# A change to a kernel

A Trainium2 kernel in raw Bass. Each change is traced through the code before it is run; then its result is given, and at the end why.

## The inputs

From the reference program:

~~~python
kernel_name = 'mk_seq_postln_d1_jaxref_r8_44db34'
~~~

The reference program's inputs, by name, type and shape:

~~~text
L0_attn_hidden_states: float32 [2, 1024, 512]
L0_attn_up_w: float32 [128, 512]
L0_attn_gate_w: float32 [128, 512]
L0_attn_local_point: float32 [128]
L0_attn_local_approx_output: float32 [512, 128]
L0_attn_fuse_weight: float32 [512, 128, 6]
L0_attn_discount_factor: float32 [6]
L0_attn_ffn_gate_w: float32 [1248, 512]
L0_attn_ffn_up_w: float32 [1248, 512]
L0_attn_ffn_down_w: float32 [512, 1248]
L0_ffn_c1_w: float32 [16, 512]
L0_ffn_c2_w: float32 [1792, 16]
L0_ffn_w1: float32 [1792, 512]
L0_ffn_w2t: float32 [1792, 512]
~~~

## The kernel

This version passes the check below. Parts that the changes do not touch are left out, as marked.

~~~python
from contextlib import ExitStack, contextmanager
import concourse.bass as bass
from concourse import mybir
F32 = mybir.dt.float32
F16 = mybir.dt.float16
BF16 = mybir.dt.bfloat16
I32 = mybir.dt.int32
U8 = mybir.dt.uint8
ALU = mybir.AluOpType
ACT = mybir.ActivationFunctionType
AX = mybir.AxisListType
ABSMAX = bass.bass_isa.ReduceOp.absmax
P = 128
TOKENS, H, S, G = 2048, 512, 128, 6
F1, F2, RANK, SPARSITY = 1248, 1792, 16, 32
THD, EPS = 2.5, 1e-5
KC = H // P
GT = 512
GROUPS = TOKENS // GT
TPG = GT // P
C1 = -(-F1 // P)
C2 = F2 // P
U1, U2 = C1 // 2, C2 // 2
BLOCKS = F2 // SPARSITY
COPIES = P // RANK
# ... lines 26 to 29 left out
W2_SLOT, W1_SLOT = 2 * H, 3 * H
W2_AT = 0
AUX_AT = W2_AT + C2 * W2_SLOT
# ... lines 33 to 49 stand in the diff
        self.engine, self.sem, self.base, self.n = engine, sem, 0, 0
    def did(self, instruction):
        instruction.then_inc(self.sem, 1)
        self.n += 1
    def settle(self):
        self.engine.wait_ge(self.sem, self.base + self.n)
# ... lines 56 to 63 left out
def program(nc, x, x_t, ug_t, point, discount, fuse_t, w1_all, c1_rep, c2_rep, w2_all, consts, out):
    ctx = ExitStack()
    with ctx:
        def sb(name, shape, dt):
            return ctx.enter_context(nc.sbuf_tensor(name, shape, dt))
        def sem(name):
            return ctx.enter_context(nc.semaphore(name))
        big = sb("big", [P, 2 * BIG_WORDS], F16)
        big16, big32 = big[:, :], big[:, :].bitcast(F32)
        rows = sb("rows", [P, GROUPS * TPG, H], F32)
        xs = sb("xs", [P, GROUPS * 2 * KC * GT], F16)
        work = sb("work", [P, 2 * 3072], F16)
        work32 = work[:, :].bitcast(F32)
        c2_stack = sb("c2_stack", [P, F2], BF16)
        c1_parts = sb("c1_parts", [P, 2 * KC * P], F16)
        const_sb = sb("const_sb", [P, CONST_COLS], F32)
        ident16 = sb("ident16", [P, P], F16)
        rev16 = sb("rev16", [P, SPARSITY], F16)
        winner = sb("winner", [P, GROUPS * TPG, BLOCKS], U8)
        point_sb = sb("point_sb", [P, 1], F32)
# ... lines 84 to 91 stand in the diff
        w_max, w_exp, w_scale, w_inv = sc[:, 28:30], sc[:, 30:32], sc[:, 32:34], sc[:, 34:36]
        gate_out, up_out, down_out = sc[:, 36:40], sc[:, 40:44], sc[:, 44:48]
        spare, hid_out = sc[:, 48:52], sc[:, 52:53]
        factor = sc[:, 53:53 + G]
        c1_part, c1_all, c1_exp, c1_scale, c1_inv = [sc[:, i:i + 1] for i in range(59, 64)]
# ... lines 97 to 109 stand in the diff
            at = 2 * W1_AT + k * 2 * H + part * H
            return lambda a, n: big16[:, bass.ds(s * (2 * W1_SLOT) + (at + a), n)]
        def w2_part(c, k, part):
            at = 2 * W2_AT + k * 2 * H + part * H
            return lambda a, n: big16[:, bass.ds(c * (2 * W2_SLOT) + (at + a), n)]
        def x_part16(g, part, kc, a=0, n=GT):
            return xs[:, bass.ds(g * (2 * KC * GT) + ((part * KC + kc) * GT + a), n)]
# ... lines 117 to 126 stand in the diff
        z_rest = words(a32 + H, P)
        z_hi = big16[:, a16 + 256:a16 + 384].bitcast(BF16)
        z_mid = big16[:, a16 + 384:a16 + 512].bitcast(BF16)
        z_stack = big16[:, a16 + 512:a16 + 640].bitcast(BF16)
# ... lines 131 to 133 left out
        lower16 = words(a32 + H + 1248, P // 2).bitcast(BF16)
# ... lines 135 to 139 left out
        pa, pb, pick_a, pick_b = bank("pa"), bank("pb"), bank("pick_a"), bank("pick_b")
        acc = [bank(f"acc{t}") for t in range(TPG)]
        pick_bank = [pick_a, pick_b]
        fuse_in = [sem(f"fuse_in{i}") for i in range(3)]
        vectors_in, small_in, c2_in = sem("vectors_in"), sem("small_in"), sem("c2_in")
        first_in = [sem(f"first_in{kc}") for kc in range(KC)]
        xt_in = [sem("xt_in0"), sem("xt_in1")]
        rows_in = [sem(f"rows_in{g}") for g in range(GROUPS)]
        w1_in = [sem("w1_in0"), sem("w1_in1")]
# ... lines 149 to 175 stand in the diff
        @block.sync
        def _(sp):
            for kc in range(KC):
                sp.dma_start(ug[:, kc * 2 * S:(kc + 1) * 2 * S], ug_t[:, kc * 2 * S:(kc + 1) * 2 * S]).then_inc(first_in[kc], 16)
                sp.dma_start(xt[0][:, kc * GT:(kc + 1) * GT], x_t[:, kc, 0:GT]).then_inc(first_in[kc], 16)
            def load_xt(g):
                sp.dma_start(xt[g % 2].rearrange("p (k t) -> p k t", k=KC),
                             x_t[:, :, g * GT:(g + 1) * GT]).then_inc(xt_in[g % 2], 16)
            def load_rows(g):
                sp.dma_start(rows[:, g * TPG:(g + 1) * TPG, :],
# ... lines 186 to 198 stand in the diff
                load_rows(1 + i)
                g = 2 + i
                sp.wait_ge(delta_pre_ready, g - 1)
                sp.wait_ge(xlo_ready, g - 1)
# ... lines 203 to 220 left out
        def _(pe):
# ... lines 222 to 228 left out
            def second_product(pair, j, weights, first, last, done=None, free=None):
                for t in range(TPG):
                    if free is not None:
                        pe.wait_ge(banks_added, free(t))
                    if t == 0 or free is not None:
                        apart(pe, tensor_passed)
                    for ap, wp in ((0, 0), (0, 1), (1, 0)):
                        mm = nc.tensor.matmul(acc[t][:, :], act_part(pair, j, ap, t * P, P), weights(wp)(0, H),
                                              start=(first and ap == wp), stop=(last and ap == 1))
# ... lines 238 to 268 stand in the diff
                for part in range(2):
                    for kc in range(KC):
                        mm = nc.tensor.transpose(dst[:, :].bitcast(F16)[:, part * H + kc * P:part * H + (kc + 1) * P],
                                                 x1_part[part][:, kc * P:(kc + 1) * P], ident16[:, :])
                mm.then_inc(x1t_ready, 1)
# ... lines 274 to 304 left out
            def down(g, u, kind, tile=None):
                before = g * U1 + u - 1
                for j in range(2):
# ... lines 308 to 311 left out
                    second_product(before, j, lambda part: w1_part(slot, 2, part), first, last,
                                   done=down_ready if last else None,
                                   free=(lambda t: added(1, g - 1, t)) if first else None)
                    if tile is not None:
                        if j == 0:
# ... lines 317 to 346 stand in the diff
                    c = (u - 1) * 2 + j if kind != "last" else C2 - 2 + j
                    pe.wait_ge(act_lo, N1 + before * 2 + j + 1)
                    first, last = kind == "first" and j == 0, kind == "last" and j == 1
# ... lines 350 to 404 left out
                    unit2(g, 3 * i + 2, z2(tile), none, s(tile, 0), "middle")
                    unit2(g, 3 * i + 3, s(tile, 1), none, s(tile, 2), "middle")
                    if i == 0:
                        unit2(g, 4, s(tile, 3), none, none, "middle")
# ... lines 409 to 419 left out
            for t in range(TPG):
                for j in range(2):
                    for ap, wp in ((0, 0), (0, 1), (1, 0)):
                        mm = nc.tensor.matmul(acc[t][:, :], act_part(before + GROUPS * U1, j, ap, t * P, P),
                                              w2_part(C2 - 2 + j, 1, wp)(0, H), start=False, stop=(j == 1 and ap == 1))
                mm.then_inc(sparse_ready, 1)
# ... lines 426 to 441 stand in the diff
                               scale=x_scale[:, bass.ds(g, 1)]).then_inc(xhi_ready, 1)
            def w1_high(d0, d1):
                for d in range(d0, d1):
                    s = C1 - 1 - d
                    for k in range(3):
                        if d:
# ... lines 448 to 464 stand in the diff
                    n = g * C1 + u * 2 + j
                    act.wait_ge(gate_ready, n + 1)
                    if not start:
                        act.wait_ge(act_lo, n - 1)
                    apart(act, act_passed)
                    act.activation(act32[j], pa[:, :], ACT.Silu, scale=gate_out[:, bass.ds(g, 1)]).then_inc(silu_ready, 1)
# ... lines 471 to 474 left out
                    act.activation(act_part(pair, j, 0), act32[j], ACT.Copy).then_inc(act_hi, 1)
                    if weights is not None and j == 0:
                        w2_high(weights, weights + 1)
                    if tile is not None:
                        if j == 0:
                            x1_high(tile)
# ... lines 481 to 487 stand in the diff
                act.activation(x1_part[0], rows[:, bass.ds(tile, 1), :].rearrange("p a m -> p (a m)"), ACT.Copy,
                               scale=X1_SCALE).then_inc(x1_hi, 1)
            def x1t_copy(g, t, src):
# ... lines 491 to 493 left out
                act.activation(dst[:, :, bass.ds(t * P, P)], src[:, :].bitcast(F16).rearrange("p (k t) -> p k t", k=2 * KC),
                               ACT.Copy).then_inc(x1t_copied, 1)
            def w2_high(c0, c1):
                act.wait_ge(w_scaled, 2)
                with act.Fori(c0, c1) as c:
                    for k in range(2):
                        act.wait_ge(w2_lo, c * 2 + (k + 1))
# ... lines 501 to 511 stand in the diff
                    swiglu(g, u, tile=g * TPG + u - (TPG + 1))
                swiglu(g + 1, 0)
            with act.Fori(1, U1) as u:
# ... lines 515 to 533 left out
            with act.Fori(2, GROUPS) as g:
                with act.Fori(0, U2) as u:
                    hidden(g, u)
        @block.gpsimd
# ... lines 538 to 555 stand in the diff
        @block.vector
        def _(dve):
            v = nc.vector
            steps = Steps(dve, vstep)
            step, settle = steps.did, steps.settle
            dve.sem_inc(banks_added, TPG)
            dve.sem_inc(score_used, PICKS)
            dve.sem_inc(w2_lo, 2)
            def power_scales(m, e, s, inv, signal):
                m, e, s, inv = (a.bitcast(I32) for a in (m, e, s, inv))
                step(v.tensor_scalar(e, m, 0x7F800000, None, ALU.bitwise_and))
                settle()
                step(v.tensor_scalar(e, e, float((127 - 40) << 23), float((127 + 40) << 23), ALU.max, ALU.min))
                settle()
                step(v.tensor_scalar(inv, e, float(-(TOP << 23)), None, ALU.add))
                v.tensor_scalar(s, e, -1.0, float((254 + TOP) << 23), ALU.mult, ALU.add).then_inc(signal, 1)
            def take_tile(tile, t, scalar):
                r = rows[:, bass.ds(tile, 1), :].rearrange("p a m -> p (a m)")
                v.scalar_tensor_tensor(out=r, in0=acc[t][:, :], scalar=scalar, in1=r,
                                       op0=ALU.mult, op1=ALU.add).then_inc(banks_added, 1)
# ... lines 576 to 597 stand in the diff
                v.tensor_reduce(w_part[:, col:col + 1], src[:, i * half:(i + 1) * half], axis=AX.X, op=ALU.max,
                                apply_absolute_value=True).then_inc(max_part, 1)
            def w1_low(d0, d1):
                for d in range(d0, d1):
                    s = C1 - 1 - d
                    for k in range(3):
                        dve.wait_ge(w1_hi, 3 * d + k + 1)
                        v.scalar_tensor_tensor(out=w1_part(s, k, 1)(0, H), in0=w1_raw[:, s * W1_SLOT + k * H:s * W1_SLOT + (k + 1) * H],
                                               scalar=w_scale[:, 0:1], in1=w1_part(s, k, 0)(0, H),
                                               op0=ALU.mult, op1=ALU.subtract).then_inc(w1_lo, 1)
            def scale_phase1():
                dve.wait_ge(max_ready, MAX_ORDER.index(("w", 1)) + 1)
                step(v.tensor_tensor(w_max[:, 0:1], w_all[:, 0:1], w_all[:, 1:2], ALU.max))
                settle()
                power_scales(w_max[:, 0:1], w_exp[:, 0:1], w_scale[:, 0:1], w_inv[:, 0:1], w_scaled)
            def scale_phase1_sums():
                dve.wait_ge(w_scaled, 1)
                dve.wait_ge(x_scaled, GROUPS)
                settle()
                step(v.tensor_scalar(gate_out, x_inv, w_inv[:, 0:1], None, ALU.mult))
                step(v.tensor_scalar(up_out, x_scale, w_scale[:, 0:1], 2.0 ** -59, ALU.mult, ALU.mult))
                settle()
                step(v.scalar_tensor_tensor(out=spare, in0=gate_out, scalar=2.0 ** 59, in1=gate_out, op0=ALU.mult, op1=ALU.mult))
# ... lines 621 to 682 stand in the diff
                dve.wait_ge(silu_ready, n + 1)
                v.scalar_tensor_tensor(out=act32[j], in0=pb[:, :], scalar=up_out[:, bass.ds(g, 1)], in1=act32[j],
                                       op0=ALU.mult, op1=ALU.mult).then_inc(swiglu_ready, 1)
# ... lines 686 to 722 left out
            def x1_low(tile):
                dve.wait_ge(x1_hi, tile + 1)
                v.scalar_tensor_tensor(out=x1_part[1], in0=rows[:, bass.ds(tile, 1), :].rearrange("p a m -> p (a m)"),
                                       scalar=X1_SCALE, in1=x1_part[0], op0=ALU.mult, op1=ALU.subtract).then_inc(x1_lo, 1)
            def stack_z(tile, src):
                dve.wait_ge(z_ready, tile + 1)
# ... lines 729 to 747 stand in the diff
                s = src[:, 0:PICK_COLS].rearrange("p (b j) -> p b j", j=SPARSITY)
                h = hit[b].rearrange("p (b j) -> p b j", j=SPARSITY)
# ... lines 750 to 759 left out
            def w2_low(c0, c1):
                dve.wait_ge(w_scaled, 2)
                with dve.Fori(c0, c1) as c:
                    for k in range(2):
                        dve.wait_ge(w2_hi, c * 2 + (k + 1))
# ... lines 765 to 792 stand in the diff
                swiglu(g, u, 0)
                pick(tile, 1, pick_b)
                if nxt is not None:
                    x1_low(nxt)
                pick(tile, 2, pick_a)
                swiglu(g, u, 1)
                pick(tile, 3, pick_b)
            TILE_STEPS = Z_STEPS + PICKS * PICK_STEPS
            def group1(g):
                moments(g - 1, 1)
                swiglu(g, 1, 0)
                normalise(g - 1, x1_ready)
                swiglu(g, 1, 1)
                x1_low(g * TPG - TPG)
                with steps.loop(2, U1, TILE_STEPS) as u:
                    unit1(g, u, (g - 1) * TPG + (u - 2), (g - 1) * TPG + (u - 1))
# ... lines 809 to 871 left out
def constants():
    import numpy as np
# ... lines 874 to 883 stand in the diff
           L0_ffn_c1_w, L0_ffn_c2_w, L0_ffn_w1, L0_ffn_w2t):
    import numpy as np
# ... lines 886 to 889 left out
    X = a(L0_attn_hidden_states).reshape(TOKENS, H)
# ... lines 891 to 897 left out
    down = padded(a(L0_attn_ffn_down_w), 1).T.reshape(C1, P, H).transpose(1, 0, 2)
    w1 = chunks_first(a(L0_ffn_w1)).reshape(P, C2, H)
    w2 = a(L0_ffn_w2t).reshape(C2, P, H).transpose(1, 0, 2)
    fuse = np.concatenate([a(L0_attn_local_approx_output)[:, :, None], a(L0_attn_fuse_weight)], axis=2)
# ... lines 902 to 911 left out
        "c2_rep": np.tile(a(L0_ffn_c2_w).T, (COPIES, 1)),
# ... lines 913 to 922 left out
~~~

## The check

Each version is built for the chip and then run in the instruction-level simulator with its race detector on. The run must end, and the outputs must be finite and agree with the reference within bounds. A version can fail by a data race, a semaphore race, a deadlock, NaN or inf, wrong values, a read of memory that it has not written, or a refusal by the build. The simulator fills memory that was never written with NaN and refuses most reads of bytes that still belong to an earlier tile.

## Change 1, to the kernel above

~~~diff
--- before.py
+++ after.py
@@ -33,17 +33,19 @@
 AUX_WORDS = 2048
 W1_AT = AUX_AT + AUX_WORDS
 BIG_WORDS = W1_AT + C1 * W1_SLOT
+TERMS = G + 1
+RING = 3
 XT_AT = W2_AT
 FUSE_AT = XT_AT + 2 * KC * GT
-UG_AT = FUSE_AT + (G + 1) * H
+UG_AT = FUSE_AT + (TERMS + 1) * H
 TERM_AT = UG_AT + KC * 2 * S
-DELTA_AT = TERM_AT + (G + 1) * GT
-assert DELTA_AT + 3 * GT <= AUX_AT
+assert TERM_AT + TERMS * GT <= W1_AT - W1_SLOT
 TOP = 13
 X1_SCALE = 2.0 ** 9
 HID_SCALE = 2.0 ** -17
-CONST_COLS = 6 + SPARSITY + P
-MAX_ORDER = [("x", 0), ("c1", 0), ("x", 1), ("w", 0), ("x", 2), ("w", 1), ("x", 3), ("w", 2)]
+CONST_COLS = 4 + SPARSITY + P
+MAX_ORDER = [("x", 0), ("t", 0), ("c1", 0), ("x", 1), ("t", 1), ("w", 0), ("x", 2), ("t", 2), ("w", 1), ("x", 3), ("t", 3),
+             ("w", 2)]
 LOWER = 2.0 ** 34
 class Steps:
     def __init__(self, engine, sem):
@@ -84,8 +86,9 @@
         disc_sb = sb("disc_sb", [P, G], F32)
         sc = sb("sc", [P, 64], F32)
         small = sb("small", [P, 44], F32)
-        slice_mask = [const_sb[:, i:i + 1] for i in range(6)]
-        ident32 = const_sb[:, 6 + SPARSITY:6 + SPARSITY + P]
+        z_later, z_last, c2_later, c2_last = [const_sb[:, i:i + 1] for i in range(4)]
+        rev32 = const_sb[:, 4:4 + SPARSITY]
+        ident32 = const_sb[:, 4 + SPARSITY:4 + SPARSITY + P]
         x_part, x_all = sc[:, 0:4], sc[:, 4:8]
         w_part, w_all = sc[:, 8:12], sc[:, 12:16]
         x_exp, x_scale, x_inv = sc[:, 16:20], sc[:, 20:24], sc[:, 24:28]
@@ -97,13 +100,24 @@
         stats = small[:, 0:24].rearrange("p (t s) -> p t s", t=TPG)
         mv = small[:, 24:32].rearrange("p (t s) -> p t s", t=TPG)
         ve, y, ya = small[:, 32:36], small[:, 36:40], small[:, 40:44]
+        t_part, t_all = small[:, 0:4], small[:, 4:8]
+        t_exp, t_scale, t_inv, t_in = small[:, 8:12], small[:, 12:16], small[:, 16:20], small[:, 20:24]
+        f_part, f_max, f_exp, f_scale, f_inv = small[:, 24:27], small[:, 27:28], small[:, 28:29], small[:, 29:30], small[:, 30:31]
+        fuse_scale = small[:, 31:31 + TERMS]
+        u_max, d_max, d_two, k_two, factor_max = [small[:, i:i + 1] for i in range(38, 43)]
         def words(at, n):
             return big32[:, at:at + n]
         xt = [words(XT_AT + i * KC * GT, KC * GT) for i in range(2)]
-        fuse = [words(FUSE_AT + m * H, H) for m in range(G + 1)]
+        fuse_raw = [words(FUSE_AT + (m + 1) * H, H) for m in range(TERMS)]
         ug = words(UG_AT, KC * 2 * S)
-        term = [words(TERM_AT + m * GT, GT) for m in range(G + 1)]
-        delta, keep, delta_keep = [words(DELTA_AT + i * GT, GT) for i in range(3)]
+        def fuse_part(m, part):
+            at = 2 * (FUSE_AT + m * H) + part * H
+            return big16[:, at:at + H]
+        def term_part(m, part, a=0, n=GT):
+            at = 2 * (TERM_AT + m * GT) + part * GT + a
+            return big16[:, at:at + n]
+        term = [work32[:, i * GT:(i + 1) * GT] for i in range(RING)]
+        delta, keep, delta_keep = [work32[:, (RING + i) * GT:(RING + i + 1) * GT] for i in range(3)]
         w1_raw = words(W1_AT - W1_SLOT, C1 * W1_SLOT)
         w2_raw = words(W2_AT + W2_SLOT, C2 * W2_SLOT)
         def w1_part(s, k, part):
@@ -117,10 +131,11 @@
         act32 = [work32[:, j * GT:(j + 1) * GT] for j in range(2)]
         def act_part(pair, j, part, a=0, n=GT):
             return work[:, bass.ds((pair % 2) * (4 * GT) + (4 * GT + (2 * j + part) * GT + a), n)]
-        c2_raw = work32[:, 0:F2]
-        c2_round = work[:, 2 * F2:3 * F2].bitcast(BF16)
-        assert 3 * F2 <= 6144
-        c1_raw = xs[:, (GROUPS - 1) * 2 * KC * GT:(GROUPS - 1) * 2 * KC * GT + 2 * KC * P].bitcast(F32)
+        def spare_x(g, a, n):
+            return xs[:, g * 2 * KC * GT + a:g * 2 * KC * GT + a + n]
+        c2_raw = spare_x(GROUPS - 2, 0, 2 * F2).bitcast(F32)
+        c1_raw = spare_x(GROUPS - 1, 0, 2 * KC * P).bitcast(F32)
+        c2_round = spare_x(GROUPS - 1, 2 * KC * P, F2).bitcast(BF16)
         a32 = AUX_AT
         x1_part = [big16[:, 2 * a32 + i * H:2 * a32 + (i + 1) * H] for i in range(2)]
         a16 = 2 * (a32 + H)
@@ -149,27 +164,37 @@
         w2_in = [sem("w2_in0"), sem("w2_in1")]
         out_done = sem("out_done")
         u_ready, delta_pre_ready, taylor_ready = sem("u_ready"), sem("delta_pre_ready"), sem("taylor_ready")
+        term_used = sem("term_used")
         gate_ready, up_ready, down_ready = sem("gate_ready"), sem("up_ready"), sem("down_ready")
         x1t_ready, z_ready, score_ready = sem("x1t_ready"), sem("z_ready"), sem("score_ready")
         hid_ready, sparse_ready = sem("hid_ready"), sem("sparse_ready")
-        factor_ready, fuse_scaled, u_copied, xhi_ready = sem("factor_ready"), sem("fuse_scaled"), sem("u_copied"), sem("xhi_ready")
+        factor_ready, fuse_hi, u_copied, xhi_ready = sem("factor_ready"), sem("fuse_hi"), sem("u_copied"), sem("xhi_ready")
+        term_hi, c2_cast = sem("term_hi"), sem("c2_cast")
         silu_ready, act_hi = sem("silu_ready"), sem("act_hi")
         w1_hi, w2_hi = sem("w1_hi"), sem("w2_hi")
         x1_hi, x1t_copied, c1_hi = sem("x1_hi"), sem("x1t_copied"), sem("c1_hi")
-        act_lo, max_ready = sem("act_lo"), sem("max_ready")
+        act_lo, max_ready, term_lo = sem("act_lo"), sem("max_ready"), sem("term_lo")
         vstep = sem("vstep")
         delta_ready, terms_ready, banks_added = sem("delta_ready"), sem("terms_ready"), sem("banks_added")
+        u_measured, term_scaled, fuse_scaled, fuse_lo, c2_rest = [
+            sem(n) for n in ("u_measured", "term_scaled", "fuse_scaled", "fuse_lo", "c2_rest")]
         max_part, x_scaled, w_scaled, xlo_ready = sem("max_part"), sem("x_scaled"), sem("w_scaled"), sem("xlo_ready")
         w1_lo, w2_lo, swiglu_ready = sem("w1_lo"), sem("w2_lo"), sem("swiglu_ready")
         x1_ready, x1_lo, z_stacked, score_used = sem("x1_ready"), sem("x1_lo"), sem("z_stacked"), sem("score_used")
         c1_scaled, c1_lo = sem("c1_scaled"), sem("c1_lo")
+        f_scaled, t_scaled = sem("f_scaled"), sem("t_scaled")
         c2_stacked, mask_ready, rows_out = sem("c2_stacked"), sem("mask_ready"), sem("rows_out")
-        W2_UNIT, W2_FIRST = 5, 2
-        W1_EARLY = 3
+        W2_UNIT, W2_FIRST = 6, 2
+        W1_EARLY, W1_UNIT = 4, 2
         N1 = GROUPS * C1
         def added(phase, g, t):
             return TPG * (1 + GROUPS * phase) + TPG * g + (t + 1)
         act_passed, vector_passed, tensor_passed = sem("act_passed"), sem("vector_passed"), sem("tensor_passed")
+        FUSE_LOADS = ((0, 2), (2, 4), (4, TERMS))
+        def u_bank(g):
+            return (pa, pick_a)[g % 2]
+        def delta_bank(g):
+            return (pb, pick_b)[g % 2]
         def apart(engine, passed):
             engine.sem_inc(passed, 1)
         block = ctx.enter_context(nc.Block())
@@ -186,13 +211,13 @@
                              x[g * GT:(g + 1) * GT, :].rearrange("(t p) m -> p t m", p=P)).then_inc(rows_in[g], 16)
             for dst, src in ((point_sb[:, :], point), (disc_sb[:, :], discount)):
                 sp.dma_start(dst, src).then_inc(vectors_in, 16)
-            for i, (m0, m1) in enumerate(((0, 1), (1, 4), (4, G + 1))):
-                sp.dma_start(words(FUSE_AT + m0 * H, (m1 - m0) * H), fuse_t[:, m0 * H:m1 * H]).then_inc(fuse_in[i], 16)
+            for i, (m0, m1) in enumerate(FUSE_LOADS):
+                sp.dma_start(words(FUSE_AT + (m0 + 1) * H, (m1 - m0) * H), fuse_t[:, m0 * H:m1 * H]).then_inc(fuse_in[i], 16)
+            load_xt(1)
             for dst, src in ((const_sb[:, :], consts), (c1_raw, c1_rep)):
                 sp.dma_start(dst, src).then_inc(small_in, 16)
-            load_xt(1)
+            sp.dma_start(c2_raw, c2_rep).then_inc(c2_in, 16)
             load_rows(0)
-            sp.dma_start(c2_raw, c2_rep).then_inc(c2_in, 16)
             half = C1 // 2 * W1_SLOT
             for i in range(2):
                 sp.dma_start(w1_raw[:, i * half:(i + 1) * half], w1_all[:, i * half:(i + 1) * half]).then_inc(w1_in[i], 16)
@@ -238,31 +263,39 @@
                     if done is not None:
                         mm.then_inc(done, 1)
             ug_v = ug.rearrange("p (k s) -> p k s", k=KC)
-            def phase0(g, i):
-                for dst, col, done in ((pa, 0, u_ready), (pb, S, delta_pre_ready)):
+            def up_and_delta(g):
+                if g:
+                    pe.wait_ge(xt_in[g % 2], (g + 1) // 2 * 16)
+                if g >= 2:
+                    pe.wait_ge(u_copied, g - 1)
+                    pe.wait_ge(delta_ready, g - 1)
+                for dst, col, done in ((u_bank(g), 0, u_ready), (delta_bank(g), S, delta_pre_ready)):
                     for kc in range(KC):
                         if g == 0 and col == 0:
                             pe.wait_ge(first_in[kc], 32)
-                        mm = nc.tensor.matmul(dst[:, :], ug_v[:, kc, col:col + S], xt[i][:, kc * GT:(kc + 1) * GT],
+                        mm = nc.tensor.matmul(dst[:, :], ug_v[:, kc, col:col + S], xt[g % 2][:, kc * GT:(kc + 1) * GT],
                                               start=(kc == 0), stop=(kc == KC - 1))
                     mm.then_inc(done, 1)
-                for m in range(G + 1):
-                    if m == 0:
-                        pe.wait_ge(u_copied, g + 1)
-                        pe.wait_ge(fuse_in[0], 16)
-                        pe.wait_ge(banks_added, g * TPG + TPG)
-                    else:
-                        pe.wait_ge(terms_ready, g * G + m)
-                        pe.wait_ge(fuse_scaled, m)
+            def taylor(g):
+                for m in range(TERMS):
+                    pe.wait_ge(term_lo, g * TERMS + m + 1)
+                    if g == 0:
+                        pe.wait_ge(fuse_lo, m + 1)
                     for t in range(TPG):
-                        mm = nc.tensor.matmul(acc[t][:, :], term[m][:, t * P:(t + 1) * P], fuse[m],
-                                              start=(m == 0), stop=(m == G))
+                        if m == 0:
+                            pe.wait_ge(banks_added, g * TPG + t + 1)
+                        for tp, fp in ((0, 0), (0, 1), (1, 0)):
+                            mm = nc.tensor.matmul(acc[t][:, :], term_part(m, tp, t * P, P), fuse_part(m, fp),
+                                                  start=(m == 0 and tp == fp), stop=(m == G and tp == 1))
                         if m == G:
                             mm.then_inc(taylor_ready, 1)
+                    if m < G:
+                        mm.then_inc(term_used, 1)
+            up_and_delta(0)
             for g in range(GROUPS):
-                if g:
-                    pe.wait_ge(xt_in[g % 2], (g + 1) // 2 * 16)
-                phase0(g, g % 2)
+                if g + 1 < GROUPS:
+                    up_and_delta(g + 1)
+                taylor(g)
             def transposes(tile, dst, free):
                 pe.wait_ge(x1_lo, tile + 1)
                 pe.wait_ge(score_used, free)
@@ -317,30 +350,34 @@
                             transposes(tile, pick_a, tile * PICKS + 3)
                         else:
                             z_product(tile, g - 1, u - 1, pick_b, tile * PICKS + 4)
-            pe.wait_ge(xlo_ready, GROUPS)
-            pe.wait_ge(c1_lo, 1)
-            pe.wait_ge(c2_stacked, 1)
-            pe.wait_ge(banks_added, added(0, GROUPS - 1, TPG - 1))
-            pe.wait_ge(w1_lo, 3 * 2)
-            pe.wait_ge(u_copied, GROUPS)
-            pe.wait_ge(delta_ready, GROUPS)
-            unit1(0, 0, start=True)
-            pe.wait_ge(w1_lo, 3 * C1)
-            def group1(g, picks):
-                t = (lambda u: (g - 1) * TPG + (u - 1)) if picks else (lambda u: None)
+            def group1(g):
+                def t(u):
+                    return (g - 1) * TPG + (u - 1)
                 unit1(g, 1)
                 down(g, 1, "first", t(1))
                 with pe.Fori(2, U1) as u:
                     unit1(g, u, t(u - 1))
                     down(g, u, "middle", t(u))
-            group1(0, False)
+            pe.wait_ge(xlo_ready, 1)
+            pe.wait_ge(u_copied, GROUPS)
+            pe.wait_ge(delta_ready, GROUPS)
+            for u in range(U1):
+                pe.wait_ge(w1_lo, 3 * 2 * (u + 1))
+                unit1(0, u, start=(u == 0))
+                if u == 1:
+                    pe.wait_ge(banks_added, added(0, GROUPS - 1, TPG - 1))
+                if u:
+                    down(0, u, "first" if u == 1 else "middle")
+            pe.wait_ge(c1_lo, 1)
+            pe.wait_ge(c2_stacked, 1)
+            pe.wait_ge(xlo_ready, GROUPS)
             unit1(1, 0)
             down(1, 0, "last")
             with pe.Fori(1, GROUPS - 1) as g:
-                group1(g, True)
+                group1(g)
                 unit1(g + 1, 0, g * TPG - 1)
                 down(g + 1, 0, "last")
-            group1(GROUPS - 1, True)
+            group1(GROUPS - 1)
             def second2(g, u, kind, after_first):
                 before = g * U2 + u - 1
                 for j in range(2):
@@ -426,16 +463,30 @@
         @block.scalar
         def _(act):
             act.wait_ge(vectors_in, 16 * 2)
-            def copy_u(g):
+            act.activation(factor, disc_sb[:, :], ACT.Exp, scale=-1.0).then_inc(factor_ready, 1)
+            def fuse_high(m):
+                if m:
+                    act.wait_ge(fuse_lo, m)
+                act.activation(fuse_part(m, 0), fuse_raw[m], ACT.Copy, scale=fuse_scale[:, m:m + 1]).then_inc(fuse_hi, 1)
+            def terms_high(g):
                 act.wait_ge(u_ready, g + 1)
-                act.activation(term[0], pa[:, :], ACT.Copy).then_inc(u_copied, 1)
-            act.activation(factor, disc_sb[:, :], ACT.Exp, scale=-1.0).then_inc(factor_ready, 1)
-            act.wait_ge(factor_ready, 1)
-            for m in range(1, G + 1):
-                act.wait_ge(fuse_in[1 + (m > 3)], 16)
-                if m == 3:
-                    copy_u(0)
-                act.activation(fuse[m], fuse[m], ACT.Copy, scale=factor[:, m - 1:m]).then_inc(fuse_scaled, 1)
+                act.wait_ge(term_scaled, g + 1)
+                if g:
+                    act.wait_ge(term_lo, g * TERMS + 1 - RING)
+                act.activation(term[g * TERMS % RING], u_bank(g)[:, :], ACT.Copy, scale=t_in[:, g:g + 1]).then_inc(u_copied, 1)
+                for m in range(TERMS):
+                    n = g * TERMS + m
+                    if m:
+                        act.wait_ge(terms_ready, g * G + m)
+                    else:
+                        act.wait_ge(u_copied, g + 1)
+                    if g and m < G:
+                        act.wait_ge(term_used, (g - 1) * G + m + 1)
+                    elif g:
+                        act.wait_ge(taylor_ready, g * TPG)
+                    act.activation(term_part(m, 0), term[n % RING], ACT.Copy).then_inc(term_hi, 1)
+                    if g == 0:
+                        fuse_high(m)
             def x_hi(g, i):
                 act.wait_ge(x_scaled, g + 1)
                 act.activation(xs[:, bass.ds(g * (2 * KC * GT), KC * GT)], xt[i], ACT.Copy,
@@ -448,17 +499,21 @@
                             act.wait_ge(w1_lo, 3 * (d - 1) + k + 1)
                         act.activation(w1_part(s, k, 0)(0, H), w1_raw[:, s * W1_SLOT + k * H:s * W1_SLOT + (k + 1) * H],
                                        ACT.Copy, scale=w_scale[:, 0:1]).then_inc(w1_hi, 1)
+            act.wait_ge(fuse_scaled, 1)
             for g in range(GROUPS):
-                if g:
-                    copy_u(g)
-                x_hi(g, g % 2)
+                terms_high(g)
                 if g == 0:
                     act.wait_ge(c1_scaled, 1)
                     act.activation(c1_parts[:, 0:KC * P], c1_raw, ACT.Copy, scale=c1_scale).then_inc(c1_hi, 1)
-                if g == 2:
-                    act.wait_ge(w_scaled, 1)
-                    w1_high(0, W1_EARLY)
-            w1_high(W1_EARLY, C1)
+                    act.wait_ge(c2_in, 16)
+                    act.activation(c2_round, c2_raw, ACT.Copy).then_inc(c2_cast, 1)
+                    act.wait_ge(c2_rest, 1)
+                    act.activation(c2_round, c2_raw, ACT.Copy).then_inc(c2_cast, 1)
+                if g >= 2:
+                    act.wait_ge(c2_stacked, 1)
+                x_hi(g, g % 2)
+            act.wait_ge(w_scaled, 1)
+            w1_high(0, W1_EARLY)
             def swiglu(g, u, start=False, tile=None, weights=None):
                 pair = g * U1 + u
                 for j in range(2):
@@ -481,7 +536,7 @@
                         else:
                             x1t_copy(g - 1, u - 1, pick_a)
                 if weights is not None:
-                    w2_high(weights + W2_FIRST, min(weights + W2_UNIT, C2))
+                    w2_high(weights + W2_FIRST, W2_UNIT if weights == 0 else C2)
             def x1_high(tile):
                 act.wait_ge(x1_ready, tile + 1)
                 apart(act, act_passed)
@@ -501,11 +556,11 @@
                         apart(act, act_passed)
                         act.activation(w2_part(c, k, 0)(0, H), big32[:, bass.ds(c * W2_SLOT + (W2_AT + W2_SLOT + k * H), H)],
                                        ACT.Copy, scale=w_scale[:, 1:2]).then_inc(w2_hi, 1)
-            swiglu(0, 0, start=True)
-            with act.Fori(1, 3) as u:
-                swiglu(0, u)
-            for i in range(3):
-                swiglu((3 + i) // U1, (3 + i) % U1, weights=i * W2_UNIT)
+            for u in range(U1):
+                swiglu(0, u, start=(u == 0), weights=0 if u == U1 - 1 else None)
+                if u < 3:
+                    w1_high(W1_EARLY + u * W1_UNIT, W1_EARLY + (u + 1) * W1_UNIT)
+            swiglu(1, 0, weights=W2_UNIT)
             act.wait_ge(w2_lo, 2 * C2 + 2)
             with act.Fori(1, GROUPS - 1) as g:
                 with act.Fori(1, U1) as u:
@@ -538,18 +593,25 @@
         def _(pool):
             def reduce_max(i):
                 what, col = MAX_ORDER[i]
-                part, whole = {"x": (x_part, x_all), "w": (w_part, w_all), "c1": (c1_part, c1_all)}[what]
+                part, whole = {"x": (x_part, x_all), "t": (t_part, t_all), "w": (w_part, w_all), "c1": (c1_part, c1_all)}[what]
                 pool.wait_ge(max_part, i + 1)
                 nc.gpsimd.partition_all_reduce(whole[:, col:col + 1], part[:, col:col + 1], P, ABSMAX).then_inc(max_ready, 1)
             def low(pair, j, n):
                 pool.wait_ge(act_hi, n + 1)
                 nc.gpsimd.tensor_tensor(act_part(pair, j, 1), act32[j], act_part(pair, j, 0), ALU.subtract).then_inc(act_lo, 1)
-            for i in range(7):
+            def terms_low(g):
+                for m in range(TERMS):
+                    n = g * TERMS + m
+                    pool.wait_ge(term_hi, n + 1)
+                    nc.gpsimd.tensor_tensor(term_part(m, 1), term[n % RING], term_part(m, 0), ALU.subtract).then_inc(term_lo, 1)
+            for i in range(len(MAX_ORDER) - 1):
                 reduce_max(i)
+                if MAX_ORDER[i][0] == "t":
+                    terms_low(MAX_ORDER[i][1])
             with pool.Fori(0, 3) as u:
                 for j in range(2):
                     low(u, j, u * 2 + j)
-            reduce_max(7)
+            reduce_max(len(MAX_ORDER) - 1)
             with pool.Fori(3, GROUPS * (U1 + U2)) as u:
                 for j in range(2):
                     low(u, j, u * 2 + j)
@@ -576,22 +638,14 @@
             def small_constants():
                 dve.wait_ge(small_in, 16 * 2)
                 step(v.tensor_copy(ident16[:, :], ident32))
-                step(v.tensor_copy(rev16[:, :], const_sb[:, 6:6 + SPARSITY]))
+                step(v.tensor_copy(rev16[:, :], rev32))
             def stack_c2():
-                dve.wait_ge(c2_in, 16)
-                for i in range(3):
-                    step(v.tensor_copy(c2_round, c2_raw))
-                    settle()
-                    if i == 0:
-                        step(v.tensor_scalar(c2_stack[:, :], c2_round, slice_mask[3], None, ALU.mult))
-                    else:
-                        ins = v.scalar_tensor_tensor(out=c2_stack[:, :], in0=c2_round, scalar=slice_mask[3 + i],
-                                                     in1=c2_stack[:, :], op0=ALU.mult, op1=ALU.add)
-                        step(ins) if i == 1 else ins.then_inc(c2_stacked, 1)
-                    if i < 2:
-                        step(v.tensor_tensor(c2_raw, c2_raw, c2_round, ALU.subtract))
-                        settle()
-                dve.wait_ge(c2_stacked, 1)
+                dve.wait_ge(c2_cast, 1)
+                v.scalar_tensor_tensor(out=c2_raw, in0=c2_round, scalar=c2_later, in1=c2_raw,
+                                       op0=ALU.mult, op1=ALU.add).then_inc(c2_rest, 1)
+                dve.wait_ge(c2_cast, 2)
+                v.scalar_tensor_tensor(out=c2_stack[:, :], in0=c2_round, scalar=c2_last, in1=c2_raw,
+                                       op0=ALU.mult, op1=ALU.add).then_inc(c2_stacked, 1)
             def weights_max(i, src, halves, col):
                 dve.wait_ge(halves[i], 16)
                 half = src.shape[1] // 2
@@ -621,62 +675,129 @@
                 settle()
                 step(v.tensor_scalar(down_out, spare, w_inv[:, 0:1], None, ALU.mult))
                 settle()
-            for g in range(GROUPS):
-                i = g % 2
+            def fuse_max(i):
+                m0, m1 = FUSE_LOADS[i]
+                dve.wait_ge(fuse_in[i], 16)
+                step(v.tensor_reduce(f_part[:, i:i + 1], words(FUSE_AT + (m0 + 1) * H, (m1 - m0) * H), axis=AX.X, op=ALU.max,
+                                     apply_absolute_value=True))
+            def scale_fuse():
+                dve.wait_ge(factor_ready, 1)
+                step(v.tensor_reduce(factor_max, factor, axis=AX.X, op=ALU.max))
+                settle()
+                step(v.tensor_reduce(f_max, f_part, axis=AX.X, op=ALU.max))
+                settle()
+                step(v.scalar_tensor_tensor(out=f_max, in0=factor_max, scalar=1.0, in1=f_max, op0=ALU.max, op1=ALU.mult))
+                settle()
+                power_scales(f_max, f_exp, f_scale, f_inv, f_scaled)
+                dve.wait_ge(f_scaled, 1)
+                step(v.tensor_copy(fuse_scale[:, 0:1], f_scale))
+                v.tensor_scalar(fuse_scale[:, 1:TERMS], factor, f_scale, None, ALU.mult).then_inc(fuse_scaled, 1)
+            def x_max(g):
                 if g == 0:
                     for kc in range(KC):
                         dve.wait_ge(first_in[kc], 32)
                 else:
-                    dve.wait_ge(xt_in[i], 16 * ((g + 1) // 2))
-                v.tensor_reduce(x_part[:, g:g + 1], xt[i], axis=AX.X, op=ALU.max,
+                    dve.wait_ge(xt_in[g % 2], 16 * ((g + 1) // 2))
+                v.tensor_reduce(x_part[:, g:g + 1], xt[g % 2], axis=AX.X, op=ALU.max,
                                 apply_absolute_value=True).then_inc(max_part, 1)
+            def measure(g):
+                dve.wait_ge(u_ready, g + 1)
+                step(v.tensor_reduce(u_max, u_bank(g)[:, :], axis=AX.X, op=ALU.max, apply_absolute_value=True))
                 dve.wait_ge(vectors_in, 16 * 2)
                 dve.wait_ge(delta_pre_ready, g + 1)
-                v.tensor_scalar(delta, pb[:, :], point_sb[:, 0:1], None, ALU.subtract).then_inc(delta_ready, 1)
+                v.tensor_scalar(delta, delta_bank(g)[:, :], point_sb[:, 0:1], None, ALU.subtract).then_inc(delta_ready, 1)
                 dve.wait_ge(delta_ready, g + 1)
-                dve.wait_ge(u_copied, g + 1)
-                v.tensor_tensor(term[1], term[0], delta, ALU.mult).then_inc(terms_ready, 1)
+                step(v.tensor_reduce(d_max, delta, axis=AX.X, op=ALU.max, apply_absolute_value=True))
+            def bound_terms(g):
+                settle()
+                step(v.tensor_scalar(k_two, d_max, THD, 1.0, ALU.min, ALU.max))
+                step(v.tensor_tensor(d_two, d_max, d_max, ALU.mult))
+                settle()
+                step(v.tensor_tensor(k_two, k_two, k_two, ALU.mult))
+                step(v.tensor_tensor(d_two, d_two, d_two, ALU.mult))
+                settle()
+                step(v.scalar_tensor_tensor(out=d_two, in0=d_two, scalar=1.0, in1=k_two, op0=ALU.max, op1=ALU.mult))
+                settle()
+                step(v.scalar_tensor_tensor(out=d_two, in0=d_two, scalar=f_inv, in1=u_max, op0=ALU.mult, op1=ALU.mult))
+                settle()
+                v.tensor_copy(t_part[:, g:g + 1], d_two).then_inc(max_part, 1)
+            def scale_terms(g):
+                dve.wait_ge(max_ready, MAX_ORDER.index(("t", g)) + 1)
+                power_scales(t_all[:, g:g + 1], t_exp[:, g:g + 1], t_scale[:, g:g + 1], t_inv[:, g:g + 1], t_scaled)
+                dve.wait_ge(t_scaled, g + 1)
+                v.tensor_tensor(t_in[:, g:g + 1], t_scale[:, g:g + 1], f_inv, ALU.mult).then_inc(term_scaled, 1)
+            def keep_delta():
                 step(v.scalar_tensor_tensor(out=keep, in0=delta, scalar=-THD, in1=delta, op0=ALU.is_ge, op1=ALU.mult))
                 settle()
                 step(v.scalar_tensor_tensor(out=delta_keep, in0=delta, scalar=THD, in1=keep, op0=ALU.is_le, op1=ALU.mult))
-                for m in range(2, G + 1):
-                    dve.wait_ge(terms_ready, g * G + m - 1)
+            def make_terms(g):
+                for m in range(1, TERMS):
+                    n = g * TERMS + m
+                    if m == 1:
+                        dve.wait_ge(u_copied, g + 1)
+                    else:
+                        dve.wait_ge(terms_ready, g * G + m - 1)
+                    if n >= RING:
+                        dve.wait_ge(term_lo, n + 1 - RING)
                     if m == 5:
                         settle()
-                    v.tensor_tensor(term[m], term[m - 1], delta_keep if m == 5 else delta, ALU.mult).then_inc(terms_ready, 1)
-                    if m == 3:
-                        dve.wait_ge(max_ready, MAX_ORDER.index(("x", g)) + 1)
-                        power_scales(x_all[:, g:g + 1], x_exp[:, g:g + 1], x_scale[:, g:g + 1], x_inv[:, g:g + 1], x_scaled)
+                    v.tensor_tensor(term[n % RING], term[(n - 1) % RING], delta_keep if m >= 5 else delta,
+                                    ALU.mult).then_inc(terms_ready, 1)
+                    if g == 0:
+                        fuse_low(m - 1)
+                if g == 0:
+                    fuse_low(G)
+            def fuse_low(m):
+                dve.wait_ge(fuse_hi, m + 1)
+                v.scalar_tensor_tensor(out=fuse_part(m, 1), in0=fuse_raw[m], scalar=fuse_scale[:, m:m + 1], in1=fuse_part(m, 0),
+                                       op0=ALU.mult, op1=ALU.subtract).then_inc(fuse_lo, 1)
+            def x_low(g):
                 dve.wait_ge(xhi_ready, g + 1)
                 lo = xs[:, ((g * 2 + 1) * KC) * GT:((g * 2 + 2) * KC) * GT]
                 hi = xs[:, (g * 2 * KC) * GT:((g * 2 + 1) * KC) * GT]
-                v.scalar_tensor_tensor(out=lo, in0=xt[i], scalar=x_scale[:, g:g + 1], in1=hi,
+                v.scalar_tensor_tensor(out=lo, in0=xt[g % 2], scalar=x_scale[:, g:g + 1], in1=hi,
                                        op0=ALU.mult, op1=ALU.subtract).then_inc(xlo_ready, 1)
-                if g == 0:
-                    small_constants()
-                    v.tensor_reduce(c1_part, c1_raw, axis=AX.X, op=ALU.max, apply_absolute_value=True).then_inc(max_part, 1)
-                    dve.wait_ge(max_ready, 2)
-                    power_scales(c1_all, c1_exp, c1_scale, c1_inv, c1_scaled)
-                    dve.wait_ge(c1_hi, 1)
-                    v.scalar_tensor_tensor(out=c1_parts[:, KC * P:2 * KC * P], in0=c1_raw, scalar=c1_scale,
-                                           in1=c1_parts[:, 0:KC * P], op0=ALU.mult, op1=ALU.subtract).then_inc(c1_lo, 1)
-                if g == 1:
-                    stack_c2()
-                    weights_max(0, w1_raw, w1_in, 0)
-                if g == 2:
-                    weights_max(1, w1_raw, w1_in, 1)
-                    scale_phase1()
-                    w1_low(0, W1_EARLY)
-                if g == 3:
-                    scale_phase1_sums()
-                    w1_low(W1_EARLY, C1 - 1)
+            def prepare_c1():
+                v.tensor_reduce(c1_part, c1_raw, axis=AX.X, op=ALU.max, apply_absolute_value=True).then_inc(max_part, 1)
+                dve.wait_ge(max_ready, MAX_ORDER.index(("c1", 0)) + 1)
+                power_scales(c1_all, c1_exp, c1_scale, c1_inv, c1_scaled)
+                dve.wait_ge(c1_hi, 1)
+                v.scalar_tensor_tensor(out=c1_parts[:, KC * P:2 * KC * P], in0=c1_raw, scalar=c1_scale,
+                                       in1=c1_parts[:, 0:KC * P], op0=ALU.mult, op1=ALU.subtract).then_inc(c1_lo, 1)
+            def take_taylor(g):
                 dve.wait_ge(rows_in[g], 16)
                 for t in range(TPG):
                     dve.wait_ge(taylor_ready, g * TPG + t + 1)
-                    take_tile(g * TPG + t, t, 1.0)
-            w1_low(C1 - 1, C1)
-            dve.wait_ge(w1_lo, 3 * C1)
-            step(v.tensor_scalar(lower16, ident32, -LOWER, None, ALU.mult))
+                    take_tile(g * TPG + t, t, t_inv[:, g:g + 1])
+            for g in range(GROUPS):
+                x_max(g)
+                if g == 0:
+                    fuse_max(0)
+                measure(g)
+                if g == 0:
+                    fuse_max(1)
+                    fuse_max(2)
+                    scale_fuse()
+                bound_terms(g)
+                keep_delta()
+                scale_terms(g)
+                power_scales(x_all[:, g:g + 1], x_exp[:, g:g + 1], x_scale[:, g:g + 1], x_inv[:, g:g + 1], x_scaled)
+                make_terms(g)
+                if g == 0:
+                    small_constants()
+                    prepare_c1()
+                    stack_c2()
+                if g < 2:
+                    x_low(g)
+                if g:
+                    take_taylor(g - 1)
+                    if g < 3:
+                        weights_max(g - 1, w1_raw, w1_in, g - 1)
+                if g == 2:
+                    scale_phase1()
+            scale_phase1_sums()
+            w1_low(0, W1_EARLY)
+            take_taylor(GROUPS - 1)
             def swiglu(g, u, j):
                 n = g * C1 + u * 2 + j
                 dve.wait_ge(up_ready, n + 1)
@@ -729,19 +850,13 @@
                 z = src[:, 0:P]
                 step(v.tensor_copy(z_hi, z))
                 settle()
-                step(v.tensor_tensor(z_rest, z, z_hi, ALU.subtract))
+                step(v.scalar_tensor_tensor(out=z_rest, in0=z_hi, scalar=z_later, in1=z, op0=ALU.mult, op1=ALU.add))
                 settle()
                 step(v.tensor_copy(z_mid, z_rest))
                 settle()
-                step(v.tensor_tensor(z_rest, z_rest, z_mid, ALU.subtract))
-                settle()
-                step(v.tensor_scalar(z_stack, z_rest, slice_mask[2], None, ALU.mult))
-                settle()
-                step(v.scalar_tensor_tensor(out=z_stack, in0=z_mid, scalar=slice_mask[1], in1=z_stack, op0=ALU.mult, op1=ALU.add))
-                settle()
-                v.scalar_tensor_tensor(out=z_stack, in0=z_hi, scalar=slice_mask[0], in1=z_stack,
+                v.scalar_tensor_tensor(out=z_stack, in0=z_mid, scalar=z_last, in1=z_rest,
                                        op0=ALU.mult, op1=ALU.add).then_inc(z_stacked, 1)
-            Z_STEPS, PICK_STEPS = 6, 3
+            Z_STEPS, PICK_STEPS = 3, 3
             def pick(tile, k, src):
                 q = tile * PICKS + k
                 b = k % 2
@@ -765,28 +880,44 @@
                         v.scalar_tensor_tensor(out=w2_part(c, k, 1)(0, H), in0=big32[:, bass.ds(c * W2_SLOT + (W2_AT + W2_SLOT + k * H), H)],
                                                scalar=w_scale[:, 1:2], in1=w2_part(c, k, 0)(0, H),
                                                op0=ALU.mult, op1=ALU.subtract).then_inc(w2_lo, 1)
-            for u in range(3):
-                for j in range(2):
-                    swiglu(0, u, j)
-                    if u:
-                        i = 2 * (u - 1) + j
-                        dve.wait_ge(w2_in[u - 1], 16)
-                        quarter = C2 * W2_SLOT // 4
-                        step(v.tensor_reduce(x_part[:, i:i + 1], w2_raw[:, i * quarter:(i + 1) * quarter], axis=AX.X,
-                                             op=ALU.max, apply_absolute_value=True))
-            settle()
-            v.tensor_reduce(w_part[:, 2:3], x_part, axis=AX.X, op=ALU.max).then_inc(max_part, 1)
-            dve.wait_ge(max_ready, len(MAX_ORDER))
-            power_scales(w_all[:, 2:3], w_exp[:, 1:2], w_scale[:, 1:2], w_inv[:, 1:2], w_scaled)
-            settle()
-            step(v.scalar_tensor_tensor(out=hid_out, in0=w_inv[:, 1:2], scalar=2.0 ** 8, in1=w_inv[:, 1:2],
-                                        op0=ALU.mult, op1=ALU.mult))
-            for i in range(3):
-                g, u, c = (3 + i) // U1, (3 + i) % U1, i * W2_UNIT
-                swiglu(g, u, 0)
-                w2_low(c, c + W2_FIRST)
-                swiglu(g, u, 1)
-                w2_low(c + W2_FIRST, min(c + W2_UNIT, C2))
+            def w2_max(i):
+                dve.wait_ge(w2_in[i // 2], 16)
+                quarter = C2 * W2_SLOT // 4
+                step(v.tensor_reduce(x_part[:, i:i + 1], w2_raw[:, i * quarter:(i + 1) * quarter], axis=AX.X,
+                                     op=ALU.max, apply_absolute_value=True))
+            def scale_phase2():
+                settle()
+                v.tensor_reduce(w_part[:, 2:3], x_part, axis=AX.X, op=ALU.max).then_inc(max_part, 1)
+                dve.wait_ge(max_ready, len(MAX_ORDER))
+                power_scales(w_all[:, 2:3], w_exp[:, 1:2], w_scale[:, 1:2], w_inv[:, 1:2], w_scaled)
+                settle()
+                dve.wait_ge(w_scaled, 2)
+                step(v.scalar_tensor_tensor(out=hid_out, in0=w_inv[:, 1:2], scalar=2.0 ** 8, in1=w_inv[:, 1:2],
+                                            op0=ALU.mult, op1=ALU.mult))
+            for u in range(U1):
+                c = (u - (U1 - 1)) * W2_UNIT
+                swiglu(0, u, 0)
+                if u == U1 - 1:
+                    w2_low(c, c + W2_FIRST)
+                swiglu(0, u, 1)
+                if u == 0:
+                    x_low(2)
+                    x_low(3)
+                if u < 3:
+                    w1_low(W1_EARLY + u * W1_UNIT, W1_EARLY + (u + 1) * W1_UNIT)
+                if u in (2, 3):
+                    w2_max(2 * u - 4)
+                    w2_max(2 * u - 3)
+                if u == 3:
+                    dve.wait_ge(w1_lo, 3 * C1)
+                    step(v.tensor_scalar(lower16, ident32, -LOWER, None, ALU.mult))
+                    scale_phase2()
+                if u == U1 - 1:
+                    w2_low(c + W2_FIRST, c + W2_UNIT)
+            swiglu(1, 0, 0)
+            w2_low(W2_UNIT, W2_UNIT + W2_FIRST)
+            swiglu(1, 0, 1)
+            w2_low(W2_UNIT + W2_FIRST, C2)
             def unit1(g, u, tile, nxt=None):
                 stack_z(tile, pick_b)
                 pick(tile, 0, pick_a)
@@ -874,10 +1005,11 @@
     c = np.zeros((P, CONST_COLS), np.float32)
     for p in range(P):
         piece = p // RANK
-        c[p, piece // 3] = 1
-        c[p, 3 + piece % 3] = 1
-    c[:, 6:6 + SPARSITY] = np.arange(SPARSITY, 0, -1)
-    c[:, 6 + SPARSITY:] = np.eye(P)
+        for at, cut in ((0, piece // 3), (2, piece % 3)):
+            c[p, at] = -1.0 if cut >= 1 else 0.0
+            c[p, at + 1] = -1.0 if cut == 2 else 0.0
+    c[:, 4:4 + SPARSITY] = np.arange(SPARSITY, 0, -1)
+    c[:, 4 + SPARSITY:] = np.eye(P)
     return c
 def kernel(L0_attn_hidden_states, L0_attn_up_w, L0_attn_gate_w, L0_attn_local_point, L0_attn_local_approx_output,
            L0_attn_fuse_weight, L0_attn_discount_factor, L0_attn_ffn_gate_w, L0_attn_ffn_up_w, L0_attn_ffn_down_w,
~~~

### Trace

**Step 1. Hunks in order.**
- Layout constants: TERMS=7, RING=3, UG_AT, TERM_AT, CONST_COLS=164, MAX_ORDER of 12.
- Views: four mask columns; `small` split for the t/f scales; fp16 `fuse_part` and `term_part`; the ring and deltas in `work`; c1/c2 staging in `xs`.
- Semaphores: term_used, term_hi, term_lo, term_scaled, fuse_hi, fuse_lo, c2_cast, c2_rest, f_scaled, t_scaled. Two bank pairs, u_bank and delta_bank.
- SP: fuse loads moved up one slot; c2 loaded earlier.
- PE: up_and_delta(g+1) runs before taylor(g), now with fp16 products; group 0 unrolled.
- ACT: terms_high, fuse_high, c2 casts, w1/w2 interleaving.
- Pool: terms_low and a new reduction order.
- DVE: scales, bounds, terms, late x_low(2) and x_low(3), z stacking with Z_STEPS=3, w2 work at u=2..4. Constants follow.

**Step 2. Layout.** FUSE_AT=4096, UG_AT=4096+8·512=8192, TERM_AT=9216, end 12800, against w1_raw's start 14848. `fuse_part(m)` lies over `fuse_raw[m-1]`, and `fuse_high(m)` waits `fuse_lo` m, after raw[m-1] was read. The top raw slot ends at 8192, clear of ug. The ring and three deltas fill 6·512=3072 words of `work`, exactly its size. In `small`, fuse_scale is 31..37 and the next names are 38..42, of 44. In `xs`, c2_raw takes 3584 of group 2's 4096; c1_raw takes 0..1023 and c2_round 1024..2815 of group 3.

**Step 3. Are xs groups 2 and 3 overwritten early?** ACT has `if g >= 2: act.wait_ge(c2_stacked, 1)` before x_hi. c2_stacked comes from the last DVE reader, issued after prepare_c1's read of c1_raw; VectorE is strict FIFO. Closed.

**Step 4. Reduction order.** DVE raises max_part for x0, t0, c1, x1, t1, w0, x2, t2, w1, x3, t3, w2. MAX_ORDER is the same list. Pool runs terms_low(g) after each t. prepare_c1 waits max_ready 3; Pool reaches it after seven term_lo, which need term_hi 7 and terms_ready 6, all given before prepare_c1.

**Step 5. Ring by hand.** g=0: ACT writes term[0], DVE n=1,2 take slots 1,2, and n=3 waits term_lo 1 before reusing slot 0. n=4 waits 2. For g=1, n=7 (slot 1) waits term_lo 5, which releases n=4. For g=3, n=21 waits 19, releasing n=18. DVE's read of term n-3 made term n-2, which ACT had already waited for through terms_ready. `term_part(m,0)` waits term_used (g-1)·6+m+1, or taylor_ready 4g for m=6. At g=1, m=0 that is 1; at g=3, m=5 it is 18. Both match PE's counts.

**Step 6. Can the fuse chain at g=0 lock?** ACT gives term_hi 1 and fuse_hi 1, then waits terms_ready 1. DVE gives terms_ready 1, then fuse_low(0) meets fuse_hi 1. ACT's fuse_high(1) meets fuse_lo 1. The last, fuse_low(6), follows fuse_hi 7. No cycle. fuse_scale read by DVE itself is ordered by fuse_scaled → ACT → fuse_hi.

**Step 7. PE against the rest.** up_and_delta(1) needs xt_in[1]=16. up_and_delta(2) needs xt_in[0]=16 (load waits xlo_ready 1), u_copied 1 and delta_ready 1; DVE iteration 0 ends with x_low(0). ACT reaches x_hi(0) after c1_scaled, c2_cast 1, c2_rest, c2_cast 2, in DVE's own order. up_and_delta(3) needs xlo_ready 2 (iteration 1). taylor(1) needs banks_added 5..8 from take_taylor(0), also iteration 1; DVE's make_terms(1) needs only taylor(0). At g=3, terms_high needs taylor(2), which needs take_taylor(1) in iteration 2. No cycle.

**Step 8. PSUM banks.** Does DVE's u_max reduction meet ACT's copy of the same bank? ACT waits term_scaled g+1, issued after u_max is settled. PE reuse at g+2 waits u_copied and delta_ready, the latter raised after the u_max read. unit1(0,0) waits both at 4. Both new PSUM-reading vector operations have one PSUM tensor input.

**Step 9. Scales.** s=2^(13-E), inv=2^(E-13). t_in=t_scale·f_inv, the fuse side carries f_scale, so the product carries t_scale and `take_tile` applies t_inv. Bound max(1,d⁴)·k² covers m=6, since m≥5 multiplies by delta_keep. Values stay under 2^14, inside fp16. Same-engine reads are preceded by settle or a wait: f_inv by bound_terms' first settle, t_inv by a later one. Three product parts leave an error near 2^-22.

**Step 10. Stacking.** Cut 0: masks 0,0 give bf16(z). Cut 1: −1,0 give bf16(z−hi). Cut 2: −1,−1 give z−hi−mid. Columns z 0,1 and c2 2,3 match the unpacking. stack_z has three step calls, equal to Z_STEPS.

**Step 11. Phase 1, group 0.** PE waits w1_lo 6(u+1): 6, 12, 18, 24, 30. ACT and DVE cover d 0..3, then 4..5, 6..7, 8..9 after units 0, 1, 2. Unit 2's 18 is met after swiglu(0,0); unit 4's 30 after u=2. Pool's lows give act_lo 6 before it blocks on max_part 12. DVE posts that after swiglu(0,3,1), whose silu n=7 needs act_lo 6. Exactly enough. n=8 needs 7, after scale_phase2. gate_out reaches ACT through later w1_lo waits. down(0,1) waits banks_added 20, from take_taylor(3), issued before swiglu.

**Step 12. w2.** ACT and DVE end slices at 6 and 14; the middle of ACT's first slice is in left-out lines. lower16 (word 16096) lies in raw slot 0 and waits w1_lo 30. w2_max needs w2_in[0] at u=2, after all w1_low and x_low(3). x1_high waits w2_lo 30.

**Step 13. Does the w2 load overwrite xt before x_low(2) and x_low(3)?** w2_raw starts at word 1024, inside xt. The load's waits are left out. Those two reads now come after take_taylor(3), so a banks_added wait alone would no longer cover them, while xlo_ready 4 or w1_lo 30 would. The printed lines do not show a fault. The ends of the ring and act32 are ordered by term_lo 28 → PE → gate_ready.

**Step 14. Weighing.** No printed place fails. The riskiest new access is the reuse of ring slots and term_part across three engines, closed by `dve.wait_ge(term_lo, n + 1 - RING)` and `act.wait_ge(term_used, (g - 1) * G + m + 1)`. The residual doubt is the unseen w2 load wait, a data race if it were weak. The forecast is a pass.

Verdict before the run: it passes the check (chance of passing: 80 in 100).

### Result

The version passed the check.

## Why change 1 passed

A near version failed with a data race:

~~~text
RaceCondition: Single-core race (core 0)
READ(small) without proper synchronization with prior op WRITE(small) which is DVE instruction #6, but this READ is only synchronized with DVE instructions through #4.
Prior Instruction I-6657 : DVE TensorReduce wait:S[fuse_in1]>=16 out=[dt.float32@small_set+25:[[44, 128], [1, 1]]] in=[dt.float32@big_set+5632:[[31744, 128], [1, 1024]]] op=AluOpType.max axis=AxisListType.X apply_absolute_value=True  update:S[vstep]++1
Current Instruction I-6662 : DVE TensorReduce out=[dt.float32@small_set+27:[[44, 128], [1, 1]]] in=[dt.float32@small_set+24:[[44, 128], [1, 3]]] op=AluOpType.max axis=AxisListType.X  update:S[vstep]++1
~~~

From that version to this one:

~~~diff
--- before.py
+++ after.py
@@ -684,4 +684,5 @@
                 dve.wait_ge(factor_ready, 1)
                 step(v.tensor_reduce(factor_max, factor, axis=AX.X, op=ALU.max))
+                settle()
                 step(v.tensor_reduce(f_max, f_part, axis=AX.X, op=ALU.max))
                 settle()
@@ -909,4 +910,6 @@
                     w2_max(2 * u - 3)
                 if u == 3:
+                    dve.wait_ge(w1_lo, 3 * C1)
+                    step(v.tensor_scalar(lower16, ident32, -LOWER, None, ALU.mult))
                     scale_phase2()
                 if u == U1 - 1:
~~~

`scale_fuse()` was the easiest place to break. `fuse_max(0)`, `fuse_max(1)` and `fuse_max(2)` write the columns of `f_part`, which the `f_max` reduction reads on the same engine. The added `settle()` after `factor_max` waits until `vstep` counts every earlier `step`, so all three columns have landed.

The near version lacks that `settle()`. Its message names I-6657, whose input starts at `big_set+5632` with 1024 words: 4096 + 3·512, the (2, 4) load of `fuse_max(1)`. It writes `small_set+25`. I-6662 reads three words from `small_set+24`, synchronised only through DVE #4 while the write is #6. `dve.wait_ge(factor_ready, 1)` does not help, because ACT raises it after waiting only for `vectors_in`, not for any of these DVE writes.

The deciding rule is in the message and the Trainium skill's VectorE page: in-order issue does not make a same-engine read-after-write safe; a semaphore does. That page also measured that one intervening DVE op removes the stale read. Two operations separate this pair, so harm on a chip is unclear and was not run.

The cross-engine ring holds by `dve.wait_ge(term_lo, n + 1 - RING)` and ACT's corresponding wait, and the `term_part` slots by `term_used` and `taylor_ready`.

The trace in hindsight. The forecast was right. Steps 5 to 8 and 11 decided it with recounted waits: `term_lo` 19 frees slot 0 for n=21, `term_used` reaches 18, and `banks_added` 20 follows `take_taylor(3)`. Step 9 covered the critical place only in general, "Same-engine reads are preceded by settle or a wait"; it named `f_inv` and `t_inv` but never traced `f_part` into `f_max`, the pair in the near message. Step 13 left the w2 load's wait open on left-out lines; the pass settles that for the simulator. Step 12 also left the middle of ACT's first w2 slice unseen.

To carry over. When a change adds small reductions chained on VectorE, check for each result that a wait that covers its completion (on its own or a later DVE count, or through another engine that had waited for it, as in fuse_scaled → ACT → fuse_hi) or an explicit drain stands before the first read, even with other DVE operations or a wait on another engine's semaphore between them.
